# Relational GNN layer with residual layernorm: ordering the edge-position computation before the shared ring buffer is cleared, on both paths

A Trainium2 kernel in raw Bass, reviewed for correctness before it was run.

## The reference

~~~python
import numpy as np
import jax
import jax.numpy as jnp
def _softmax(x, axis=-1):
    return jax.nn.softmax(x, axis=axis)
def _gelu(x):
    return jax.nn.gelu(x, approximate=True)
def _silu(x):
    return jax.nn.silu(x)
def _sigmoid(x):
    return jax.nn.sigmoid(x)
def _layernorm(x, axis=-1, eps=1e-05):
    m = jnp.mean(x, axis=axis, keepdims=True)
    v = jnp.var(x, axis=axis, keepdims=True)
    return (x - m) / jnp.sqrt(v + eps)
def _scatter_add(tgt, idx, src, axis=0):
    return tgt.at[idx].add(src)
def _segment_sum(src, seg, n):
    return jax.ops.segment_sum(src, seg, n)
kernel_name = 'mk_gnn_resnorm_d1_gnn_r8_1375a5'
def setup_inputs(seed: int=0):
    np.random.seed(seed)
    _w = jnp.asarray
    def _rec_inputs():
        import jax
        import jax.numpy as jnp
        _gk = jax.random.key(seed)
        x = -0.000202 + 1 * jax.random.normal(jax.random.fold_in(_gk, 1), (6250, 128), jnp.float32)
        _s = jax.random.randint(jax.random.fold_in(_gk, 2), (50000,), 0, 6250, jnp.int32)
        _d = jax.random.randint(jax.random.fold_in(_gk, 3), (50000,), 0, 6250, jnp.int32)
        _loop = jnp.arange(6250, dtype=jnp.int32)
        src = jnp.concatenate([_s, _d, _loop])
        dst = jnp.concatenate([_d, _s, _loop])
        _o = jnp.argsort(dst, stable=True)
        src = src[_o]
        dst = dst[_o]
        edge_type_40 = jax.random.randint(jax.random.fold_in(_gk, 13), (106250,), 0, 40, jnp.int32)
        return (x, src, dst, edge_type_40)
    x, src, dst, edge_type_40 = _rec_inputs()
    def _L0_gnn_setup():
        import jax, jax.numpy as jnp
        import numpy as np
        N, E, D, R = (6250, 200000, 128, 40)
        DIFFUSION_STEPS = 1
        key = jax.random.key(seed)
        ks = jax.random.split(key, 8)
        return {'h': jax.random.normal(ks[0], (N, D), dtype=jnp.float32), 'rFeatures': jax.random.normal(ks[1], (R, D), dtype=jnp.float32), 'relation_weights': jax.random.normal(ks[2], (R, D, D), dtype=jnp.float32) * (1.0 / np.sqrt(D)), 'loop_weight': jax.random.normal(ks[3], (D, D), dtype=jnp.float32) * (1.0 / np.sqrt(D)), 'norm': jax.random.uniform(ks[4], (N, 1), dtype=jnp.float32), 'edge_src': jax.random.randint(ks[5], (E,), 0, N, dtype=jnp.int32), 'edge_dst': jax.random.randint(ks[6], (E,), 0, N, dtype=jnp.int32), 'edge_type': jax.random.randint(ks[7], (E,), 0, R, dtype=jnp.int32)}
    _L0_gnn_all = _L0_gnn_setup()
    _L0_gnn_in = {k: v for k, v in _L0_gnn_all.items() if k in ('rFeatures', 'relation_weights', 'loop_weight')}
    del _L0_gnn_all
    return {'x': x, 'src': src, 'dst': dst, 'edge_type_40': edge_type_40, 'L0_gnn_rFeatures': _L0_gnn_in['rFeatures'], 'L0_gnn_relation_weights': _L0_gnn_in['relation_weights'], 'L0_gnn_loop_weight': _L0_gnn_in['loop_weight']}
def reference(x, src, dst, edge_type_40, L0_gnn_rFeatures, L0_gnn_relation_weights, L0_gnn_loop_weight):
    import jax
    import jax.numpy as jnp
    def _L0_gnn_ref(h, rFeatures, relation_weights, loop_weight, norm, edge_src, edge_dst, edge_type):
        import jax, jax.numpy as jnp
        import numpy as np
        N, E, D, R = (6250, 200000, 128, 40)
        DIFFUSION_STEPS = 1
        n, d = h.shape
        r = relation_weights.shape[0]
        seg = edge_dst.astype(jnp.int32) * r + edge_type.astype(jnp.int32)
        for _ in range(DIFFUSION_STEPS):
            S = jax.ops.segment_sum(h[edge_src], seg, num_segments=n * r).reshape(n, r, d)
            cnt = jax.ops.segment_sum(jnp.ones(edge_src.shape, h.dtype), seg, num_segments=n * r).reshape(n, r)
            agg = jnp.einsum('nrd,rdf->nf', S, relation_weights) + cnt @ rFeatures
            h = agg * norm
        h = jax.nn.relu(h + h @ loop_weight)
        return h
    deg = jnp.maximum(jax.ops.segment_sum(jnp.ones(dst.shape, jnp.float32), dst, num_segments=6250), 1.0)
    deg_isqrt = deg ** (-0.5)
    x = _layernorm(x + _L0_gnn_ref(x, L0_gnn_rFeatures, L0_gnn_relation_weights, L0_gnn_loop_weight, deg_isqrt[:, None], src, dst, edge_type_40), axis=-1)
    return x
_drawn_inputs = setup_inputs
def setup_inputs(seed=0):
    import zlib
    import numpy as np
    out = dict(_drawn_inputs(seed))
    spreads = {}
    factors = {}
    for name, (base, spread) in spreads.items():
        noise = np.random.default_rng([zlib.crc32(name.encode()), seed]).standard_normal(out[name].shape)
        drawn = base * np.exp(spread * noise) if base else spread * noise
        out[name] = jnp.asarray(drawn.astype(out[name].dtype))
    for name, factor in factors.items():
        out[name] = (out[name] * factor).astype(out[name].dtype)
    return out
~~~

## The kernel before

This version failed with a data race:

~~~text
RaceCondition: Single-core race (core 0)
WRITE(ring) without proper synchronization with prior op READ(ring) which is DVE instruction #38, but this WRITE is only synchronized with DVE instructions through #37.
Prior Instruction I-1618 : DVE TensorScalarPtr wait:S[meta]>=12 out=[dt.int16@pos_set:[[1176, 1], [24, 49], [1, 17]]] in=[dt.int32@ring_set+20900:[[28700, 1], [1, 833]], 140, dt.int32@ring_set+21750:[[28700, 1], [1, 833]]] op0=AluOpType.mult reverse0=False op1=AluOpType.add reverse1=False apply_transpose=False is_tensor_scalar_addr=False is_scalar_tensor_tensor=True is_tensor_tensor_scan=False negate_second_output=False  update:S[pos_ready]++1
Current Instruction I-1624 : DVE TensorCopy wait:S[parts_stored]>=80 out=[dt.float32@ring_set:[[28700, 128], [700, 41], [1, 12]]] in=[dt.float32@zeros_set:[[492, 128], [1, 492]]] 
~~~

~~~python
from contextlib import ExitStack
import concourse.bass as bass
from concourse import mybir
ALU = mybir.AluOpType
AX = mybir.AxisListType
F32 = mybir.dt.float32
BF16 = mybir.dt.bfloat16
FP16 = mybir.dt.float16
I32 = mybir.dt.int32
I16 = mybir.dt.int16
F32R = mybir.dt.float32r
P = 128
N, E, D, R = 6250, 106250, 128, 40
EPS = 1e-05
BLOCK = P
BLOCKS = -(-N // BLOCK)
LAST_ROWS = N - (BLOCKS - 1) * BLOCK
TPB = 17
TILES = BLOCKS * TPB
FULL = E // P
REST = E - FULL * P
assert TILES * P >= E
WIN = 12
COLS = R + 1
SEGS = 5
SEG = BLOCK + WIN
AHEAD = 5
COLS_T = TILES + TPB
POS = 24
HOTS = 9
HALF = 9
HALVES = [range(0, HALF), range(HALF, TPB)]
SUMS_FROM = 4
SUMS_TO = 16
LN_STEPS = 10
G_NODES = 448
G_CHUNKS = BLOCKS * BLOCK // G_NODES
G_RELS = 4
G_GROUPS = R // G_RELS
G_SETUP = 2
G_STEPS = 3 + R + 3 * G_CHUNKS
assert G_CHUNKS * G_NODES == BLOCKS * BLOCK and G_GROUPS * G_RELS == R
ROWS = 50
XP = N // ROWS
CHUNK = 10
CHUNKS = ROWS // CHUNK
PARTS = 2
def bank_of(k):
    return 4 if k == TPB - 1 else k % 4
def tiles_back(k):
    return TPB if k == TPB - 1 else 4 if k >= 4 else 5
def hot_of(k):
    return HOTS - 1 if k == TPB - 1 else k % (HOTS - 1)
def build(nc, x, src_main, src_rest, dst_main, dst_rest, type_main, type_rest, r_features, relation_w, loop_w, out):
    with ExitStack() as ctx:
        def sb(name, shape, dt):
            return ctx.enter_context(nc.sbuf_tensor(name, shape, dt))
        def psum(name, shape, dt=F32):
            return ctx.enter_context(nc.psum_tensor(name, shape, dt))
        def sem(name):
            return ctx.enter_context(nc.semaphore(name))
        x_parts = nc.dram_tensor("x_parts", [N, PARTS * D], F32, kind="Internal").ap()
        w = sb("w", [P, COLS, D], F32)
        loop = sb("loop", [P, D], F32)
        ident = sb("ident", [P, P], F32)
        ones = sb("ones", [P, P], F32)
        src = sb("src", [P, COLS_T], I32)
        dst_f = sb("dst_f", [P, COLS_T], F32)
        typ_f = sb("typ_f", [P, COLS_T], F32)
        rel_f = sb("rel_f", [P, COLS_T], F32)
        key_f = sb("key_f", [P, COLS_T], F32)
        pos = sb("pos", [1, BLOCKS, POS], I16)
        iota = sb("iota", [P, R * WIN], FP16)
        ring = sb("ring", [P, COLS, SEGS * SEG], F32)
        flat = ring[:].rearrange("p r n -> p (r n)")
        def pieces():
            at = 0
            while True:
                cols = yield (flat[:, at - cols:at] if at else None)
                at += cols
        def in_ring():
            made = pieces()
            next(made)
            return made.send
        piece = in_ring()
        x_all = piece(ROWS * D)[0:XP]
        parts_all = piece(ROWS * PARTS * D)[0:XP].bitcast(F32R).rearrange("p (n c d) -> p n c d", c=PARTS, d=D)
        dst, typ = (piece(COLS_T).bitcast(I32) for _ in range(2))
        seg_i, off_i = (piece(COLS_T)[0:1].bitcast(I32) for _ in range(2))
        gap = piece(TILES)[0:1]
        blk_i = piece(TILES)[0:1].bitcast(I32)
        iota_i = piece(R * WIN).bitcast(I32)
        zeros = sb("zeros", [P, COLS, WIN], F32)
        worst = sb("worst", [P, 8], F32)
        broken = sb("broken", [P, 8], F32)
        broken_sum = sb("broken_sum", [1, 1], F32)
        general = sb("general", [1, 4], I32)
        piece = in_ring()
        g_agg, g_cnt = piece(BLOCKS * BLOCK), piece(BLOCKS * BLOCK)
        g_rows, g_rows_t, g_msg, g_type = (piece(P) for _ in range(4))
        g_hot, g_mask, g_from = piece(G_NODES), piece(R), piece(G_CHUNKS)
        idx = [sb(f"idx{h}", [P, len(HALVES[h])], I32) for h in range(2)]
        rows = sb("rows", [P, TPB, PARTS, D], F32R)
        hot = sb("hot", [P, HOTS, R * WIN], F32R)
        hot_node = sb("hot_node", [P, TPB, WIN], BF16)
        hot_type = sb("hot_type", [P, TPB, P], BF16)
        agg_sb = sb("agg_sb", [P, BLOCK], F32)
        cnt_sb = sb("cnt_sb", [P, BLOCK], F32)
        deg = sb("deg", [P, 1], F32)
        deg_root = sb("deg_root", [P, 1], F32)
        var_eps = sb("var_eps", [P, 1], F32)
        var_root = sb("var_root", [P, 1], F32)
        norm = sb("norm", [P, 1], F32)
        h_sb = sb("h_sb", [P, D], F32)
        x_blk = sb("x_blk", [P, D], F32)
        y_sb = sb("y_sb", [P, D], F32)
        y_sum = sb("y_sum", [P, 1], F32)
        mean = sb("mean", [P, 1], F32)
        y_mid = sb("y_mid", [P, D], F32)
        y_sq = sb("y_sq", [P, D], F32)
        rstd = sb("rstd", [P, 1], F32)
        out_sb = sb("out_sb", [P, D], F32)
        win_ps = [psum(f"win_ps{b}", [P, COLS, WIN]) for b in range(5)]
        agg_ps = psum("agg_ps", [P, BLOCK])
        fin_ps = psum("fin_ps", [P, D + 1])
        g_prod_ps = psum("g_prod_ps", [P, G_RELS, D])
        g_turn_ps, g_agg_ps, g_cnt_ps = (
            win_ps[b][:].rearrange("p r n -> p (r n)")[:, 0:n] for b, n in ((2, P), (3, G_NODES), (4, G_NODES)))
        broken_ps = fin_ps[0:1, 0:8]
        lo_ps = [win_ps[b][:].rearrange("p r n -> p (r n)") for b in range(2)]
        x_loaded = [sem(f"x_loaded{c}") for c in range(CHUNKS)]
        edges_loaded = sem("edges_loaded")
        w_loaded = sem("w_loaded")
        padded = sem("padded")
        iota_done = sem("iota_done")
        const_done = sem("const_done")
        split_act = sem("split_act")
        split_dve = sem("split_dve")
        parts_stored = sem("parts_stored")
        meta = sem("meta")
        lo_spread = sem("lo_spread")
        pos_ready = sem("pos_ready")
        ring_zero = sem("ring_zero")
        broken_done = sem("broken_done")
        broken_summed = sem("broken_summed")
        path_known = sem("path_known")
        g_idx = sem("g_idx")
        g_gathered = sem("g_gathered")
        g_turned = sem("g_turned")
        g_copied = sem("g_copied")
        g_products = sem("g_products")
        g_step = sem("g_step")
        g_parts = sem("g_parts")
        idx_loaded = [sem(f"idx_loaded{h}") for h in range(2)]
        gathered = [sem(f"gathered{k}") for k in range(TPB)]
        types_ready = sem("types_ready")
        hot_ready = sem("hot_ready")
        tile_done = sem("tile_done")
        copied = sem("copied")
        added = sem("added")
        merged = sem("merged")
        cleared = sem("cleared")
        sums_done = sem("sums_done")
        agg_ready = sem("agg_ready")
        fin_done = sem("fin_done")
        ln = sem("ln")
        rooted = sem("rooted")
        x_blk_loaded = sem("x_blk_loaded")
        stored = sem("stored")
        def at_least(eng, s, v):
            if not isinstance(v, int) or v > 0:
                eng.wait_ge(s, v)
        def known(i, low):
            return not isinstance(i, int) or i >= low
        def seg_start(eng, block):
            if isinstance(block, int):
                return block % SEGS * SEG
            return eng.snap((block % SEGS) * SEG, min_val=0, max_val=(SEGS - 1) * SEG)
        def positions(eng, regs, i):
            eng.load(regs, pos[0:1, i, 0:TPB] if isinstance(i, int) else pos[:].rearrange("p b k -> p (b k)")[
                0:1, bass.ds(i * POS, TPB)])
            return [eng.snap(r, min_val=0, max_val=SEGS * SEG - WIN - 1) for r in regs]
        def path(eng, in_order, in_general):
            eng.wait_ge(path_known, 1)
            which = eng.alloc_register(f"path_{eng.engine.name}")
            eng.load(which, general[0:1, 0:1])
            with eng.If_eq(which, 0):
                in_order()
            with eng.Else():
                in_general()
        def g_tiles(tile):
            def loop_on(eng):
                tile(0)
                with eng.Fori(1, TILES) as t:
                    tile(t)
            return loop_on
        def column(t):
            return slice(t, t + 1) if isinstance(t, int) else bass.ds(t, 1)
        def nodes(c):
            return slice(c * BLOCK, (c + 1) * BLOCK) if isinstance(c, int) else bass.ds(c * BLOCK, BLOCK)
        def g_finish(eng, step):
            step(3, False, False, True)
            with eng.Fori(4, BLOCKS + 1) as i:
                step(i, False, False, True)
            for i in range(BLOCKS + 1, BLOCKS + 3):
                step(i, False, False, True)
        block = ctx.enter_context(nc.Block())
        @block.sync
        def _(sp):
            for t, main in ((src, src_main), (dst, dst_main), (typ, type_main)):
                sp.dma_start(t[:, 0:FULL], main).then_inc(edges_loaded, 16)
            x_v = x.rearrange("(p n) d -> p n d", n=ROWS)
            for c in range(CHUNKS):
                n = slice(c * CHUNK, (c + 1) * CHUNK)
                sp.dma_start(x_all.rearrange("p (n d) -> p n d", d=D)[:, n], x_v[:, n]).then_inc(x_loaded[c], 16)
                if c == 0:
                    sp.wait_ge(padded, 1)
                    for t, rest in ((src, src_rest), (dst, dst_rest), (typ, type_rest)):
                        sp.dma_start(t[0:REST, FULL:FULL + 1], rest).then_inc(edges_loaded, 16)
            parts_v = x_parts.rearrange("(p n) c -> p n c", n=ROWS)
            for c in range(CHUNKS):
                n = slice(c * CHUNK, (c + 1) * CHUNK)
                sp.wait_ge(split_dve, c + 1)
                sp.dma_start(parts_v[:, n], parts_all[:, n].rearrange("p n c d -> p n (c d)").bitcast(F32)).then_inc(
                    parts_stored, 16)
            sp.dma_start(w[:, 0:R, :], relation_w.rearrange("r d f -> d r f")).then_inc(w_loaded, 16)
            sp.wait_ge(const_done, 1)
            sp.dma_start(w[0:R, R, :], r_features).then_inc(w_loaded, 16)
            sp.dma_start(loop[:], loop_w).then_inc(w_loaded, 16)
            sp.dma_start(x_blk[:], x[0:P, :]).then_inc(x_blk_loaded, 16)
            sp.wait_ge(edges_loaded, 6 * 16)
            def load_indices(i):
                for h, ks in enumerate(HALVES):
                    if known(i, 1):
                        for k in ks:
                            sp.wait_ge(gathered[k], i * 16)
                    t = i * TPB + ks[0]
                    sp.dma_start(idx[h][:], src[:, t:t + len(ks)] if isinstance(i, int) else src[
                        :, bass.ds(t, len(ks))]).then_inc(idx_loaded[h], 16)
            def in_order():
                load_indices(0)
                with sp.Fori(1, BLOCKS) as i:
                    load_indices(i)
            def g_load(t):
                if not isinstance(t, int):
                    sp.wait_ge(g_step, t * G_STEPS + G_SETUP)
                sp.dma_start(idx[0][:, 0:1], src[:, column(t)]).then_inc(g_idx, 16)
            path(sp, in_order, lambda: g_tiles(g_load)(sp))
        @block.gpsimd
        def _(pool):
            nc.gpsimd.memset(src[:, FULL:], 0)
            nc.gpsimd.memset(typ[:, FULL:], 0)
            nc.gpsimd.memset(dst[:, FULL:], N).then_inc(padded, 1)
            nc.gpsimd.memset(w[:, R, :], 0.0)
            nc.gpsimd.memset(ones[:], 1.0)
            nc.gpsimd.memset(ident[:], 0.0).then_inc(const_done, 1)
            nc.gpsimd.iota(iota_i, pattern=[[1, R * WIN]], base=0, channel_multiplier=0)
            nc.gpsimd.iota(blk_i, pattern=[[1, BLOCKS], [0, TPB]], base=0, channel_multiplier=0).then_inc(iota_done, 1)
            pool.wait_ge(const_done, 1)
            nc.gpsimd.affine_select(out=ident[:], in_=ident[:], compare_op=ALU.not_equal, fill=1.0, base=0,
                                    pattern=[[-1, P]], channel_multiplier=1).then_inc(const_done, 1)
            used = [pool.alloc_register(f"used{n}") for n in range(2)]
            pool.wait_ge(parts_stored, CHUNKS * 16)
            def gathers(i):
                for h, ks in enumerate(HALVES):
                    pool.wait_ge(idx_loaded[h], (i + 1) * 16)
                    for k in ks:
                        if known(i, 1):
                            now, then = used[k % 2], used[(k + 1) % 2]
                            pool.wait_ge(tile_done, now)
                            pool.reg_add(then, now, 1)
                        pool.indirect_dma_start(
                            rows[:, k].rearrange("p c d -> p (c d)").bitcast(F32), None, x_parts,
                            bass.IndirectOffsetOnAxis(ap=idx[h][:, k - ks[0]:k - ks[0] + 1], axis=0),
                        ).then_inc(gathered[k], 16)
            def in_order():
                gathers(0)
                pool.reg_mov(used[TPB % 2], 1)
                with pool.Fori(1, BLOCKS) as i:
                    pool.reg_mov(used[0], used[TPB % 2])
                    gathers(i)
            def g_gather():
                pool.indirect_dma_start(g_rows, None, x, bass.IndirectOffsetOnAxis(ap=idx[0][:, 0:1], axis=0)).then_inc(
                    g_gathered, 16)
            def in_general():
                pool.wait_ge(g_step, G_SETUP)
                pool.wait_ge(g_idx, 16)
                g_gather()
                pool.reg_mov(used[1], 32)
                with pool.Fori(1, TILES):
                    pool.reg_mov(used[0], used[1])
                    pool.wait_ge(g_idx, used[0])
                    pool.reg_add(used[1], used[0], 16)
                    g_gather()
            path(pool, in_order, in_general)
        @block.scalar
        def _(act):
            for c in range(CHUNKS):
                n = slice(c * CHUNK, (c + 1) * CHUNK)
                m = slice(c * CHUNK * D, (c + 1) * CHUNK * D)
                act.wait_ge(x_loaded[c], 16)
                nc.scalar.copy(parts_all[:, n, 0, :], x_all[:, m].rearrange("p (n d) -> p n d", d=D)).then_inc(
                    split_act, 1)
            regs = [act.alloc_register(f"act_pos{k}") for k in range(TPB)]
            def step(i, tiles, sums, fin):
                if tiles:
                    if isinstance(i, int):
                        act.wait_ge(pos_ready, 1)
                    start = positions(act, regs, i)
                for k in range(TPB):
                    if tiles:
                        t = i * TPB + k
                        if k == 0:
                            if isinstance(i, int) and i == 0:
                                act.wait_ge(ring_zero, 1)
                            if known(i, 4):
                                act.wait_ge(cleared, i - 3)
                        act.wait_ge(tile_done, t + 1)
                        at_least(act, copied, t)
                        nc.scalar.copy(ring[:, :, bass.ds(start[k] + 1, WIN - 1)],
                                       win_ps[bank_of(k)][:, :, 1:WIN]).then_inc(copied, 1)
                    if sums and k == 8:
                        c = i - 2
                        if known(i, 3):
                            act.wait_ge(merged, i - 2)
                        at_least(act, fin_done, c)
                        if not tiles or not known(i, 3):
                            act.wait_ge(copied, min(i, BLOCKS) * TPB)
                            act.wait_ge(added, min(i, BLOCKS) * TPB)
                        s = seg_start(act, c)
                        nc.scalar.copy(cnt_sb[:], ring[:, R, bass.ds(s, BLOCK)] if not isinstance(s, int) else
                                       ring[:, R, s:s + BLOCK]).then_inc(agg_ready, 1)
                    if sums and k == TPB - 1:
                        act.wait_ge(sums_done, i - 1)
                        nc.scalar.copy(agg_sb[:], agg_ps[:]).then_inc(agg_ready, 1)
                    if fin:
                        c = i - 3
                        if k == 5:
                            act.wait_ge(ln, c * LN_STEPS + 1)
                            nc.scalar.sqrt(deg_root[:], deg[:]).then_inc(rooted, 1)
                        if k == 10 and known_less(i, BLOCKS + 2):
                            act.wait_ge(ln, c * LN_STEPS + 4)
                            nxt = x[(c + 1) * P:min((c + 2) * P, N), :] if isinstance(c, int) else x[
                                bass.ds((c + 1) * P, P), :]
                            act.dma_start(x_blk[0:nxt.shape[0], :], nxt).then_inc(x_blk_loaded, 16)
                        if k == 12:
                            act.wait_ge(ln, c * LN_STEPS + 8)
                            nc.scalar.sqrt(var_root[:], var_eps[:]).then_inc(rooted, 1)
                        if k == 16:
                            act.wait_ge(ln, (c + 1) * LN_STEPS)
                            to = out[c * P:min((c + 1) * P, N), :] if isinstance(c, int) else out[bass.ds(c * P, P), :]
                            act.dma_start(to, out_sb[0:to.shape[0], :]).then_inc(stored, 16)
            def known_less(i, high):
                return not isinstance(i, int) or i < high
            def g_turn(t):
                act.wait_ge(g_turned, t + 1)
                nc.scalar.copy(g_rows_t, g_turn_ps).then_inc(g_copied, 1)
            def g_finish_step(i, tiles, sums, fin):
                c = i - 3
                act.wait_ge(g_step, G_SETUP + TILES * G_STEPS)
                at_least(act, fin_done, c)
                nc.scalar.copy(cnt_sb[:], g_cnt[:, nodes(c)]).then_inc(agg_ready, 1)
                act.wait_ge(sums_done, c + 1)
                nc.scalar.copy(agg_sb[:], agg_ps[:]).then_inc(agg_ready, 1)
                step(i, tiles, sums, fin)
            def in_general():
                g_tiles(g_turn)(act)
                g_finish(act, g_finish_step)
            path(act, lambda: run(act, step), in_general)
            act.wait_ge(stored, BLOCKS * 16)
        @block.vector
        def _(dve):
            done = [0]
            def chain(ins):
                done[0] += 1
                ins.then_inc(meta, 1)
                dve.wait_ge(meta, done[0])
            nc.vector.memset(zeros[:], 0.0)
            dve.wait_ge(iota_done, 1)
            nc.vector.tensor_copy(iota[:], iota_i)
            dve.wait_ge(edges_loaded, 6 * 16)
            nc.vector.tensor_copy(typ_f[:], typ)
            chain(nc.vector.tensor_copy(dst_f[:], dst))
            dve.wait_ge(lo_spread, 1)
            half = COLS_T // 2
            for b in range(2):
                c = slice(b * half, (b + 1) * half)
                ins = nc.vector.tensor_tensor(rel_f[:, c], dst_f[:, c], lo_ps[b][:, 0:half], ALU.subtract)
            chain(ins)
            for c in range(CHUNKS):
                n = slice(c * CHUNK, (c + 1) * CHUNK)
                dve.wait_ge(split_act, c + 1)
                nc.vector.tensor_tensor(
                    parts_all[:, n, 1, :], x_all[:, c * CHUNK * D:(c + 1) * CHUNK * D].rearrange("p (n d) -> p n d", d=D),
                    parts_all[:, n, 0, :].bitcast(F32), ALU.subtract).then_inc(split_dve, 1)
            first = half - 1
            nc.vector.tensor_tensor(key_f[:, 0:first], dst_f[:, 0:first], lo_ps[0][:, 1:half], ALU.subtract)
            chain(nc.vector.tensor_tensor(key_f[:, first:TILES], dst_f[:, first:TILES],
                                          lo_ps[1][:, 0:TILES - first], ALU.subtract))
            chain(nc.vector.memset(worst[:], 0.0))
            nc.vector.tensor_reduce(worst[:, 0:1], rel_f[:, 0:TILES], AX.X, ALU.max)
            nc.vector.tensor_reduce(worst[:, 1:2], rel_f[:, 0:TILES], AX.X, ALU.min)
            nc.vector.tensor_reduce(worst[:, 2:3], key_f[:, 0:TILES], AX.X, ALU.max)
            chain(nc.vector.tensor_tensor(gap, dst_f[0:1, 1:TILES + 1], dst_f[0:1, 0:TILES], ALU.subtract))
            nc.vector.tensor_reduce(worst[0:1, 3:4], gap, AX.X, ALU.max)
            nc.vector.tensor_copy(worst[0:1, 4:5], dst_f[0:1, 0:1])
            chain(nc.vector.tensor_scalar(seg_i[:], dst[0:1, :], 7, None, ALU.arith_shift_right))
            chain(nc.vector.tensor_tensor(gap, seg_i[:, 0:TILES], blk_i, ALU.subtract))
            nc.vector.tensor_reduce(worst[0:1, 5:6], gap, AX.X, ALU.max)
            chain(nc.vector.tensor_reduce(worst[0:1, 6:7], gap, AX.X, ALU.min))
            for n, (op, limit) in enumerate(((ALU.is_gt, WIN - 1), (ALU.is_lt, 0), (ALU.is_gt, 0), (ALU.is_gt, WIN - 1),
                                             (ALU.is_gt, WIN - 1), (ALU.is_gt, 1), (ALU.is_lt, -1), (ALU.is_gt, 0))):
                ins = nc.vector.tensor_scalar(broken[:, n:n + 1], worst[:, n:n + 1], float(limit), None, op)
            ins.then_inc(broken_done, 1)
            dve.wait_ge(broken_summed, 1)
            chain(nc.vector.reduce_sum(broken_sum[:], broken_ps, AX.X))
            nc.vector.tensor_copy(general[0:1, 0:1], broken_sum[:]).then_inc(path_known, 1)
            chain(nc.vector.scalar_tensor_tensor(out=key_f[:], in0=typ_f[:], scalar=float(WIN), in1=rel_f[:],
                                                 op0=ALU.mult, op1=ALU.add))
            chain(nc.vector.tensor_scalar(seg_i[:], dst[0:1, :], 7, SEGS - 1, ALU.arith_shift_right, ALU.bitwise_and))
            chain(nc.vector.tensor_scalar(off_i[:], dst[0:1, :], BLOCK - 1, None, ALU.bitwise_and))
            nc.vector.scalar_tensor_tensor(
                out=pos[:, :, 0:TPB], in0=seg_i[:, 0:TILES].rearrange("p (b k) -> p b k", k=TPB), scalar=float(SEG),
                in1=off_i[:, 0:TILES].rearrange("p (b k) -> p b k", k=TPB), op0=ALU.mult, op1=ALU.add,
            ).then_inc(pos_ready, 1)
            regs = [dve.alloc_register(f"dve_pos{k}") for k in range(TPB)]
            def one_hot(t, buffer):
                nc.vector.tensor_scalar(hot[:, buffer], iota[:], key_f[:, column(t)], None, ALU.is_equal).then_inc(
                    hot_ready, 1)
            def one_hot_types(i, h):
                ks, t = HALVES[h], i * TPB + HALVES[h][0]
                n = len(ks)
                ts = slice(t, t + n) if isinstance(t, int) else bass.ds(t, n)
                at = slice(ks[0], ks[0] + n)
                nc.vector.tensor_tensor(
                    hot_node[:, at], iota[:, 0:WIN].unsqueeze(1).to_broadcast([P, n, WIN]),
                    rel_f[:, ts].unsqueeze(2).to_broadcast([P, n, WIN]), ALU.is_equal)
                nc.vector.tensor_tensor(
                    hot_type[:, at, 0:R], iota[:, 0:R].unsqueeze(1).to_broadcast([P, n, R]),
                    typ_f[:, ts].unsqueeze(2).to_broadcast([P, n, R]), ALU.is_equal).then_inc(types_ready, 1)
            def finish(c, k):
                if k == 3:
                    dve.wait_ge(fin_done, c + 1)
                    nc.vector.tensor_scalar(deg[:], fin_ps[:, D:D + 1], 1.0, None, ALU.max).then_inc(ln, 1)
                if k == 6:
                    dve.wait_ge(rooted, 2 * c + 1)
                    nc.vector.reciprocal(norm[:], deg_root[:]).then_inc(ln, 1)
                if k == 7:
                    dve.wait_ge(ln, c * LN_STEPS + 2)
                    nc.vector.tensor_scalar(h_sb[:], fin_ps[:, 0:D], norm[:], 0.0, ALU.mult, ALU.max).then_inc(ln, 1)
                if k == 8:
                    dve.wait_ge(ln, c * LN_STEPS + 3)
                    dve.wait_ge(x_blk_loaded, (c + 1) * 16)
                    nc.vector.tensor_tensor(y_sb[:], h_sb[:], x_blk[:], ALU.add).then_inc(ln, 1)
                if k == 9:
                    dve.wait_ge(ln, c * LN_STEPS + 4)
                    nc.vector.reduce_sum(y_sum[:], y_sb[:], AX.X).then_inc(ln, 1)
                    dve.wait_ge(ln, c * LN_STEPS + 5)
                    nc.vector.tensor_scalar(mean[:], y_sum[:], 1.0 / D, None, ALU.mult).then_inc(ln, 1)
                if k == 10:
                    dve.wait_ge(ln, c * LN_STEPS + 6)
                    nc.vector.tensor_scalar(y_mid[:], y_sb[:], mean[:], None, ALU.subtract).then_inc(ln, 1)
                if k == 11:
                    dve.wait_ge(ln, c * LN_STEPS + 7)
                    nc.vector.tensor_tensor_reduce(out=y_sq[:], in0=y_mid[:], in1=y_mid[:], scale=1.0 / D, scalar=EPS,
                                                   op0=ALU.mult, op1=ALU.add, accum_out=var_eps[:]).then_inc(ln, 1)
                if k == 13:
                    dve.wait_ge(rooted, 2 * c + 2)
                    nc.vector.reciprocal(rstd[:], var_root[:]).then_inc(ln, 1)
                if k == 14:
                    dve.wait_ge(ln, c * LN_STEPS + 9)
                    at_least(dve, stored, c * 16)
                    nc.vector.tensor_scalar(out_sb[:], y_mid[:], rstd[:], None, ALU.mult).then_inc(ln, 1)
            def merge(i, tiles):
                dve.wait_ge(added, i * TPB if tiles else BLOCKS * TPB)
                if not tiles:
                    dve.wait_ge(copied, BLOCKS * TPB)
                head, tail = seg_start(dve, i - 2), seg_start(dve, i - 3)
                nc.vector.tensor_tensor(
                    ring[:, :, bass.ds(head, WIN)], ring[:, :, bass.ds(head, WIN)],
                    ring[:, :, bass.ds(tail + BLOCK, WIN)], ALU.add).then_inc(merged, 1)
            def clear(i):
                dve.wait_ge(merged, i - 2)
                dve.wait_ge(sums_done, i - 2)
                dve.wait_ge(agg_ready, 2 * (i - 2))
                old = seg_start(dve, i - 3)
                nc.vector.tensor_copy(ring[:, :, bass.ds(old, WIN)], zeros[:])
                nc.vector.tensor_copy(ring[:, :, bass.ds(old + BLOCK, WIN)], zeros[:]).then_inc(cleared, 1)
            def step(i, tiles, sums, fin):
                c = i - 3
                if tiles:
                    start = positions(dve, regs, i)
                for k in range(TPB):
                    if sums and known(i, 3) and k == 1:
                        merge(i, tiles)
                    if tiles:
                        t = i * TPB + k
                        if k == 4:
                            one_hot_types(i, 1)
                        if k == 8 and known(i, 3):
                            clear(i)
                        if k == 13:
                            one_hot_types(i + 1, 0)
                        one_hot(t + AHEAD, hot_of((k + AHEAD) % TPB))
                        dve.wait_ge(copied, t + 1)
                        at_least(dve, added, t)
                        if k == 0 and known(i, 4):
                            dve.wait_ge(cleared, i - 3)
                        a = ring[:, :, bass.ds(start[k], 1)]
                        nc.vector.tensor_tensor(a, a, win_ps[bank_of(k)][:, :, 0:1], ALU.add).then_inc(added, 1)
                    if fin:
                        finish(c, k)
            def in_order():
                dve.wait_ge(parts_stored, CHUNKS * 16)
                for s in range(SEGS):
                    nc.vector.tensor_copy(ring[:, :, s * SEG:s * SEG + WIN], zeros[:])
                    ins = nc.vector.tensor_copy(ring[:, :, s * SEG + BLOCK:(s + 1) * SEG], zeros[:])
                ins.then_inc(ring_zero, 1)
                dve.wait_ge(ring_zero, 1)
                dve.wait_ge(pos_ready, 1)
                nc.vector.memset(hot_type[:, :, R:], 0.0)
                one_hot_types(0, 0)
                for t in range(AHEAD):
                    one_hot(t, hot_of(t))
                run(dve, step)
            def g_tile(t):
                n = [t * G_STEPS + G_SETUP]
                def then(ins):
                    n[0] = n[0] + 1
                    ins.then_inc(g_step, 1)
                    dve.wait_ge(g_step, n[0])
                then(nc.vector.tensor_scalar(g_mask, iota[:, 0:R], typ_f[:, column(t)], None, ALU.is_equal))
                then(nc.vector.tensor_scalar(g_type, iota[:, 0:P], typ_f[:, column(t)], None, ALU.is_equal))
                then(nc.vector.tensor_scalar(g_from, iota[:, 0:G_CHUNKS], -float(G_NODES), dst_f[:, column(t)], ALU.mult,
                                             ALU.add))
                for r in range(R):
                    if r % G_RELS == 0:
                        dve.wait_ge(g_products, t * G_GROUPS + r // G_RELS + 1)
                    product = g_prod_ps[:, r % G_RELS, :]
                    if r == 0:
                        then(nc.vector.tensor_scalar(g_msg, product, g_mask[:, 0:1], None, ALU.mult))
                    else:
                        then(nc.vector.scalar_tensor_tensor(out=g_msg, in0=product, scalar=g_mask[:, r:r + 1], in1=g_msg,
                                                            op0=ALU.mult, op1=ALU.add))
                for q in range(G_CHUNKS):
                    then(nc.vector.tensor_scalar(g_hot, iota[:, 0:G_NODES], g_from[:, q:q + 1], None, ALU.is_equal))
                    dve.wait_ge(g_parts, t * G_CHUNKS + q + 1)
                    at = slice(q * G_NODES, (q + 1) * G_NODES)
                    then(nc.vector.tensor_tensor(g_agg[:, at], g_agg[:, at], g_agg_ps, ALU.add))
                    then(nc.vector.tensor_tensor(g_cnt[:, at], g_cnt[:, at], g_cnt_ps, ALU.add))
            def in_general():
                dve.wait_ge(parts_stored, CHUNKS * 16)
                nc.vector.memset(g_agg, 0.0).then_inc(g_step, 1)
                nc.vector.memset(g_cnt, 0.0).then_inc(g_step, 1)
                dve.wait_ge(g_step, G_SETUP)
                g_tiles(g_tile)(dve)
                g_finish(dve, step)
            path(dve, in_order, in_general)
        @block.tensor
        def _(pe):
            pe.wait_ge(meta, 1)
            pe.wait_ge(const_done, 2)
            half = COLS_T // 2
            for b in range(2):
                ins = nc.tensor.matmul(lo_ps[b][:, 0:half], ones[0:1, :], dst_f[0:1, b * half:(b + 1) * half],
                                       start=True, stop=True)
            ins.then_inc(lo_spread, 1)
            pe.wait_ge(broken_done, 1)
            nc.tensor.matmul(broken_ps, ones[:, 0:1], broken[:], start=True, stop=True).then_inc(broken_summed, 1)
            pe.wait_ge(w_loaded, 3 * 16)
            def tile(i, k):
                t = i * TPB + k
                pe.wait_ge(gathered[k], (i + 1) * 16)
                if k in (0, HALF):
                    pe.wait_ge(types_ready, 2 * i + 1 + k // HALF)
                pe.wait_ge(hot_ready, t + 1)
                at_least(pe, added, t - tiles_back(k) + 1)
                ps = win_ps[bank_of(k)][:].rearrange("p r n -> p (r n)")
                for part in range(PARTS):
                    nc.tensor.matmul(ps[:, 0:R * WIN], rows[:, k, part, :], hot[:, hot_of(k)], start=(part == 0),
                                     stop=(part == PARTS - 1))
                nc.tensor.matmul(ps[:, R * WIN:], hot_type[:, k], hot_node[:, k], start=False, stop=True,
                                 skip_group_check=True).then_inc(tile_done, 1)
            def relations(i, rs, seg):
                for r in rs:
                    ins = nc.tensor.matmul(agg_ps[:], w[:, r, :], ring[:, r, bass.ds(seg, BLOCK)], start=(r == 0),
                                           stop=(r == COLS - 1))
                if COLS - 1 in rs:
                    ins.then_inc(sums_done, 1)
            slots = SUMS_TO - SUMS_FROM
            def step(i, tiles, sums, fin):
                if sums:
                    seg = seg_start(pe, i - 2)
                for k in range(TPB):
                    if tiles:
                        tile(i, k)
                    if fin and k == 2:
                        c = i - 3
                        pe.wait_ge(agg_ready, 2 * (c + 1))
                        at_least(pe, ln, (c - 1) * LN_STEPS + 3)
                        nc.tensor.matmul(fin_ps[:, D:D + 1], cnt_sb[:], ones[:, 0:1], start=True, stop=True)
                        nc.tensor.matmul(fin_ps[:, 0:D], agg_sb[:], ident[:], start=True, stop=False)
                        nc.tensor.matmul(fin_ps[:, 0:D], agg_sb[:], loop[:], start=False, stop=True).then_inc(fin_done, 1)
                    if sums and SUMS_FROM <= k < SUMS_TO:
                        if k == SUMS_FROM:
                            if known(i, 3):
                                pe.wait_ge(merged, i - 2)
                            else:
                                pe.wait_ge(added, i * TPB)
                            at_least(pe, agg_ready, 2 * (i - 2))
                        j = k - SUMS_FROM
                        relations(i, range(COLS * j // slots, COLS * (j + 1) // slots), seg)
            def g_tile(t):
                pe.wait_ge(g_gathered, (t + 1) * 16)
                nc.tensor.transpose(g_turn_ps, g_rows, ident[:]).then_inc(g_turned, 1)
                pe.wait_ge(g_copied, t + 1)
                for j in range(G_GROUPS):
                    at_least(pe, g_step, t * G_STEPS + G_SETUP + 3 + j * G_RELS)
                    nc.tensor.matmul(g_prod_ps[:].rearrange("p r f -> p (r f)"), g_rows_t,
                                     w[:, j * G_RELS:(j + 1) * G_RELS, :].rearrange("p r f -> p (r f)"),
                                     start=True, stop=True).then_inc(g_products, 1)
                for q in range(G_CHUNKS):
                    pe.wait_ge(g_step, t * G_STEPS + G_SETUP + 3 + R + 3 * q + 1)
                    nc.tensor.matmul(g_agg_ps, g_msg, g_hot, start=True, stop=True)
                    nc.tensor.matmul(g_cnt_ps, g_type, g_hot, start=True, stop=True).then_inc(g_parts, 1)
            def g_finish_step(i, tiles, sums, fin):
                c = i - 3
                pe.wait_ge(g_step, G_SETUP + TILES * G_STEPS)
                at_least(pe, agg_ready, 2 * c)
                nc.tensor.matmul(agg_ps[:], w[:, R, :], g_cnt[:, nodes(c)], start=True, stop=False)
                nc.tensor.matmul(agg_ps[:], ident[:], g_agg[:, nodes(c)], start=False, stop=True).then_inc(sums_done, 1)
                step(i, tiles, sums, fin)
            def in_general():
                g_tiles(g_tile)(pe)
                g_finish(pe, g_finish_step)
            path(pe, lambda: run(pe, step), in_general)
def run(eng, step):
    for i in range(4):
        step(i, True, i >= 2, i >= 3)
    with eng.Fori(4, BLOCKS) as i:
        step(i, True, True, True)
    for i in range(BLOCKS, BLOCKS + 3):
        step(i, False, i < BLOCKS + 2, True)
_OUT = (N, D)
def kernel(x, src, dst, edge_type_40, L0_gnn_rFeatures, L0_gnn_relation_weights, L0_gnn_loop_weight):
    import numpy as np
    import concourse.bacc as bacc
    from concourse.bass_utils import run_bass_kernel_spmd
    nc = bacc.Bacc("TRN2", target_bir_lowering=False, num_devices=1)
    arrays = {"x": np.ascontiguousarray(x)}
    for name, a in (("src", src), ("dst", dst), ("type", edge_type_40)):
        a = np.asarray(a)
        arrays[f"{name}_main"] = np.ascontiguousarray(a[:FULL * P].reshape(FULL, P).T)
        arrays[f"{name}_rest"] = np.ascontiguousarray(a[FULL * P:].reshape(REST, 1))
    arrays["r_features"] = np.ascontiguousarray(L0_gnn_rFeatures)
    arrays["relation_w"] = np.ascontiguousarray(L0_gnn_relation_weights)
    arrays["loop_w"] = np.ascontiguousarray(L0_gnn_loop_weight)
    args = [nc.dram_tensor(k, a.shape, mybir.dt.from_np(a.dtype), kind="ExternalInput").ap() for k, a in arrays.items()]
    out = nc.dram_tensor("out", _OUT, F32, kind="ExternalOutput").ap()
    build(nc, *args, out)
    r = run_bass_kernel_spmd(nc, [arrays], core_ids=[0])
    return r.results[0]["out"]
~~~

## The change

The kernel sums gathered node features per destination and relation into windows of a five-segment SBUF ring, multiplies by the relation weights, and finishes with degree scaling, a loop matmul, ReLU and a residual layernorm. Before the main loop the same ring bytes hold staging data: the split of `x`, the edge arrays `dst` and `typ`, and the scratch rows used to compute tile positions. The change makes the vector engine wait on `pos_ready` before it reuses that memory, both where the in-order path zeroes the ring heads and tails and where the general path clears its accumulators.

~~~diff
--- before.py
+++ after.py
@@ -511,14 +511,14 @@
                     if fin:
                         finish(c, k)
             def in_order():
                 dve.wait_ge(parts_stored, CHUNKS * 16)
+                dve.wait_ge(pos_ready, 1)
                 for s in range(SEGS):
                     nc.vector.tensor_copy(ring[:, :, s * SEG:s * SEG + WIN], zeros[:])
                     ins = nc.vector.tensor_copy(ring[:, :, s * SEG + BLOCK:(s + 1) * SEG], zeros[:])
                 ins.then_inc(ring_zero, 1)
                 dve.wait_ge(ring_zero, 1)
-                dve.wait_ge(pos_ready, 1)
                 nc.vector.memset(hot_type[:, :, R:], 0.0)
                 one_hot_types(0, 0)
                 for t in range(AHEAD):
                     one_hot(t, hot_of(t))
@@ -549,8 +549,9 @@
                     then(nc.vector.tensor_tensor(g_agg[:, at], g_agg[:, at], g_agg_ps, ALU.add))
                     then(nc.vector.tensor_tensor(g_cnt[:, at], g_cnt[:, at], g_cnt_ps, ALU.add))
             def in_general():
                 dve.wait_ge(parts_stored, CHUNKS * 16)
+                dve.wait_ge(pos_ready, 1)
                 nc.vector.memset(g_agg, 0.0).then_inc(g_step, 1)
                 nc.vector.memset(g_cnt, 0.0).then_inc(g_step, 1)
                 dve.wait_ge(g_step, G_SETUP)
                 g_tiles(g_tile)(dve)
~~~

## The check

The check is the build for the chip, then a run in the instruction-level simulator with its race detector on. The run must end, and the outputs must be finite and agree with the reference within bounds. The ways it can end:

A. it passes
B. a data race: two accesses to the same memory (SBUF, PSUM or DRAM) that nothing orders, a PSUM bank conflict among them
C. a semaphore race: a wait that different increments can meet, or an increment or clear that is not ordered with a wait and can change what the wait sees
D. deadlock or hang: instructions wait on each other for ever, whether the build finds the cycle, the simulator stops, or the run times out
E. NaN or inf turns up in an output or on the way
F. wrong values: finite, but they differ from the reference by more than the check allows
G. a read of memory that was never written or still holds another tile's data, or an access out of bounds
H. the build refuses the kernel: no space, an operand or instruction that the hardware rules do not allow, or a check of the builder such as low-precision accumulation
I. the chip stops the program with an error

## The review, before the run

**The changed lines.** The reported race was the `pos` instruction reading `seg_i` and `off_i` (ring offsets 20900 and 21750) against the first zeroing copy. `dve.wait_ge(pos_ready, 1)` now precedes that copy, and `pos_ready` is incremented by that very reader. The Trainium skill (VectorE: DVE Perf Modes) says same-engine order alone is not enough for a read-after-write; here the pair is a write after a read, and the old report refused it too, so a wait on the reader's increment is a right repair. The general path gets the same wait before `memset(g_agg)`.

**Other staging pieces under the zeroing.**
- `x_all` and `parts_all`: `parts_stored >= 80` follows `split_dve`, which follows `split_act`. Safe.
- `dst`, `typ`, `gap`, `blk_i`, `iota_i`: their last readers precede chained waits, and the old report already showed synchronisation through DVE #37. Safe.
- Pieces end at 24746 of 28700 floats. Safe.

**Path taken.** The old failure was the zeroing `TensorCopy`, which exists only in `in_order`. This data therefore takes the in-order path.

**Steady-state handshakes.**
- `win_ps` reuse: PE waits `added >= t - tiles_back(k) + 1`, which matches `bank_of`. ACT and DVE reads of one bank are ordered by `copied`. Safe.
- `hot` (nine buffers) and both halves of `hot_type`: DVE has seen `copied` past the old readers. Safe.
- Counts: `types_ready` is 2 per step, `gathered[k]` is 16 per step, and `used` reaches 18 at the start of step 2. No hang found.
- PSUM: `start=True` on columns 0:480 clears the bank's bits, so the count matmul at 480:492 overwrites. Safe.

**Least trusted place: the segment number in `pos`.** Consumers use `block % SEGS * SEG` with `SEGS = 5`. The producer computes `tensor_scalar(seg_i[:], dst[0:1, :], 7, SEGS - 1, ALU.arith_shift_right, ALU.bitwise_and)`. A mask of `SEGS - 1` equals a modulo only for a power of two. Here it is `(dst >> 7) & 4`, which can only be 0 or 4.

Blocks 0 to 3 all land in segment 0 and blocks 4 to 7 all land in segment 4. Node 130 gets position 2, while `seg_start(1)` is 140. The old version stopped before any tile used these positions, so that run never tested them.

**First consequence.** Steps 0 and 1 only overwrite segment 0 in an ordered way. Tile 17's copy waits `tile_done >= 18`, and that tile's matmul waited `added >= 13`. The columns read there have all been written, so no NaN is expected.

In step 2, at `k == SUMS_FROM` (4), PE waits `added >= 34` (and 35 from tile 38). It then reads `ring[:, r, bass.ds(seg, BLOCK)]` with `seg = 0`, columns 0 to 127.

ACT meanwhile copies tiles 35 to 38 to `ring[:, :, bass.ds(start[k] + 1, WIN - 1)]`. Tile 35 begins near node 263, so it should be at segment 2, about column 287. The mask puts it near column 7, inside PE's read.

That copy waits only for `tile_done >= 36`, issued before the PE read, and for ACT's own earlier copies. PE knows ACT only through tile 34. Neither direction is ordered. DVE's `a + win_ps` adds for tiles 35 onward collide with the same read. ACT's `cnt_sb` read of row R at `k == 8` also collides with later adds.

The intended layout would keep the segments being written apart from the one being summed, so the existing waits would suffice. With the mask they do not. The detector should stop the run before a wrong output can be compared; without it the sums would be wrong. The repair is a true modulo, or subtracting five times the quotient.

**Numerics.** Positions, keys and one-hot comparisons are exact. The split of `x` into two float32r parts is reasonable.

Chances: A 4%, B 83%, C 2%, D 3%, E 1%, F 5%, G 1%, H 1%, I 0%.

Forecast: B

## The result

The version failed with a data race.

~~~text
RaceCondition: Single-core race (core 0)
READ(ring) without proper synchronization with prior op WRITE(ring) which is Activation instruction #41, but this READ is only synchronized with Activation instructions through #40.
Prior Instruction I-780 : ACT TensorCopy out=[dt.float32@ring_set:R[Activation_tmp_785][[28700, 128], [700, 41], [1, 11]]] in=[dt.float32@win_ps1_set+1:[[492, 128], [12, 41], [1, 11]]]  update:S[copied]++1
Current Instruction I-3845 :  PE Matmult wait:S[added]>=34 out=[dt.float32@agg_ps_set:[[128, 128], [1, 128]]] in=[dt.float32@ring_set:[[28700, 128], [1, 128]], dt.float32@w_set:[[5248, 128], [1, 128]]] start_tensor_calc=True stop_tensor_calc=False tile_size=(128, 128) tile_position=(0, 0) 
~~~

## The repair

A later version passed the same check. Against the failing version:

~~~diff
--- before.py
+++ after.py
@@ -27,6 +27,9 @@
 AHEAD = 5
 COLS_T = TILES + TPB
 POS = 24
+ROUND_SHIFT = 10
+ROUND_MULT = -(-(1 << ROUND_SHIFT) // SEGS)
+assert all(b * ROUND_MULT >> ROUND_SHIFT == b // SEGS for b in range(BLOCKS + 1))
 HOTS = 9
 HALF = 9
 HALVES = [range(0, HALF), range(HALF, TPB)]
@@ -417,11 +420,15 @@
             nc.vector.tensor_copy(general[0:1, 0:1], broken_sum[:]).then_inc(path_known, 1)
             chain(nc.vector.scalar_tensor_tensor(out=key_f[:], in0=typ_f[:], scalar=float(WIN), in1=rel_f[:],
                                                  op0=ALU.mult, op1=ALU.add))
-            chain(nc.vector.tensor_scalar(seg_i[:], dst[0:1, :], 7, SEGS - 1, ALU.arith_shift_right, ALU.bitwise_and))
-            chain(nc.vector.tensor_scalar(off_i[:], dst[0:1, :], BLOCK - 1, None, ALU.bitwise_and))
+            rounds = seg_i[:, 0:TILES]
+            chain(nc.vector.tensor_scalar(off_i, dst[0:1, :], BLOCK - 1, None, ALU.bitwise_and))
+            chain(nc.vector.scalar_tensor_tensor(out=blk_i, in0=seg_i[:, 0:TILES], scalar=float(SEG),
+                                                 in1=off_i[:, 0:TILES], op0=ALU.mult, op1=ALU.add))
+            chain(nc.vector.tensor_scalar(rounds, rounds, float(ROUND_MULT), None, ALU.mult))
+            chain(nc.vector.tensor_scalar(rounds, rounds, ROUND_SHIFT, None, ALU.arith_shift_right))
             nc.vector.scalar_tensor_tensor(
-                out=pos[:, :, 0:TPB], in0=seg_i[:, 0:TILES].rearrange("p (b k) -> p b k", k=TPB), scalar=float(SEG),
-                in1=off_i[:, 0:TILES].rearrange("p (b k) -> p b k", k=TPB), op0=ALU.mult, op1=ALU.add,
+                out=pos[:, :, 0:TPB], in0=rounds.rearrange("p (b k) -> p b k", k=TPB), scalar=-float(SEGS * SEG),
+                in1=blk_i.rearrange("p (b k) -> p b k", k=TPB), op0=ALU.mult, op1=ALU.add,
             ).then_inc(pos_ready, 1)
             regs = [dve.alloc_register(f"dve_pos{k}") for k in range(TPB)]
             def one_hot(t, buffer):
~~~

## Which parts matter

Each of these was run through the same check:

- only the part of the repair at lines 30 to 30 (from `HOTS = 9`) of the failing version: failed with a data race, as before

## Why

**The fault.** It is in the producer of the tile positions, which the change did not touch:

`tensor_scalar(seg_i[:], dst[0:1, :], 7, SEGS - 1, ALU.arith_shift_right, ALU.bitwise_and)`

With `SEGS = 5` the mask is 4, so `seg_i` can only be 0 or 4. The code that sums, merges and clears a segment uses `block % SEGS * SEG` in `seg_start`. The two agree for block 0 and disagree for block 1, which gets position 0 to 127 instead of 140 to 267.

**The ACT instruction.** `CHUNKS` is 50 // 10 = 5, so ACT instructions #1 to #5 are the split copies and tile t is #(6 + t) until the `cnt_sb` copy of step 2. #41 is therefore tile 35, which is step 2, `k == 1`. `bank_of(1)` is 1, matching `win_ps1_set` in the message.

**The PE instruction.** The wait `added>=34` comes from `pe.wait_ge(added, i * TPB)` at i = 2. It stands at `k == SUMS_FROM`, before relation 0, and `seg_start(0)` is 0. The matmul reads columns 0 to 127.

Just before it, tile 38 waited for `added` >= 38 - 4 + 1 = 35. DVE's add of tile 34 waits for `copied` >= 35. So PE has seen ACT through tile 34, which is #40, exactly as reported. Tile 35's copy itself waits only for its own matmul and ACT's earlier copies, and nothing makes PE's read wait for it.

**Why they overlap.** The in-order path is taken only if each tile's first destination lies within one block of the tile's own block. Tile 35 belongs to block 2, so its first node is in block 1, 2 or 3. The mask sends all three to segment 0. The copy then writes from `start + 1` within columns 1 to 138, and meets PE's columns for any start below 127.

With a true modulo the copy begins at column 141 or later. `added >= 34` is then enough for block 0, because only tiles of blocks 0 and 1 can write it.

**The repair.**
- It drops the masked line, so `seg_i` keeps the plain `dst >> 7` computed earlier.
- `blk_i` becomes block * 140 + offset.
- `rounds` becomes block * 205 >> 10, which the assert checks equals block // 5 for 0 to 49.
- `pos` becomes `blk_i` - 700 * `rounds`, that is (block % 5) * 140 + offset.

The new lines add only two more `meta` waits of DVE on itself and no wait between PE and ACT, so the race goes because the addresses no longer meet. This is a cure, not a silencing. The constants and the assert alone were run and failed with a data race as before, so the arithmetic lines are what count. Writing `off_i` for `off_i[:]` names the same bytes.

The moved and the added `pos_ready` wait are not the cause. The earlier report on `seg_i` and `off_i` no longer appears, and those waits stay in the passing version.

**Not settled.** The register value for tile 35 is not printed. The path test bounds its segment but not its exact column.

## On a chip

By the code, yes: blocks 1 to 3 are written into segment 0 while segments 1 to 3 receive no tile, so the results would be wrong whatever the timing (not run). The PE read is also unordered against the ACT write, and the Trainium skill (Trainium Architecture — The Big Picture) calls unsynchronised concurrent access to the same memory a real hazard.

## The review in hindsight

The review was right in letter and cause. Two steps decided it. The first was comparing producer with consumer: "A mask of `SEGS - 1` equals a modulo only for a power of two." The second was counting waits: "PE knows ACT only through tile 34", which the message confirms as #40 against #41.

One part was thin. It answered the never-written question for steps 0 and 1 ("so no NaN is expected"), which holds there, but took it no further and then said "without it the sums would be wrong". In step 3 PE reads columns 140 to 267, and under the mask no tile ever writes columns 152 to 267. Only heads and tails are zeroed, and the staging pieces end at 24746 of 28700 floats, so relations from 36 on hold bytes nobody wrote there. Without the race detector the simulator would more likely have met a read of memory that was never written than finite wrong sums (not run). The forecast is unaffected, because the race comes in step 2.

## What to carry to other kernels

When a ring index is computed in two places, work both formulas for the first few blocks. A mask of size minus one is a modulo only for a power of two. A race message can mean a wrong address rather than a missing wait, so first check whether the two accesses were ever meant to touch the same segment. When a change clears one race, trace the code after the old stopping point, since the earlier run never tested it.
